# A change to a kernel

A Trainium2 kernel in raw Bass. Each change is traced through the code before it is run; then its result is given, and at the end why.

## The inputs

From the reference program:

~~~python
kernel_name = 'mk_gnn_ffn_d2_gnn_r8_a9b782'
~~~

The reference program's inputs, by name, type and shape:

~~~text
x: float32 [6250, 256]
src: int32 [206250]
dst: int32 [206250]
edge_type_16: int32 [206250]
edge_weight: float32 [206250]
edge_weight1: float32 [206250, 1]
L0_gnn_weight: float32 [16, 256, 256]
L0_ffn_attention_mask: float32 [8, 1, 1, 512]
L0_ffn_wr: float32 [256, 1]
L0_ffn_br: float32 [1]
L0_ffn_w1: float32 [256, 1024]
L0_ffn_b1: float32 [1024]
L0_ffn_w2: float32 [1024, 256]
L0_ffn_b2: float32 [256]
L1_gnn_W1: float32 [256, 256]
L1_gnn_b1: float32 [256]
L1_gnn_W2: float32 [256, 256]
L1_gnn_b2: float32 [256]
L1_ffn_Wg: float32 [256, 8]
L1_ffn_bg: float32 [8]
L1_ffn_bias: float32 [8]
L1_ffn_W1: float32 [8, 256, 512]
L1_ffn_b1: float32 [8, 512]
L1_ffn_W2: float32 [8, 512, 256]
L1_ffn_b2: float32 [8, 256]
~~~

## The kernel

This version passes the check below. Parts that the changes do not touch are left out, as marked.

~~~python
from contextlib import ExitStack
import concourse.bass as bass
from concourse import mybir
ALU = mybir.AluOpType
ACT = mybir.ActivationFunctionType
F32 = mybir.dt.float32
I32 = mybir.dt.int32
BF16 = mybir.dt.bfloat16
AX_X = mybir.AxisListType.X
P = 128
N = 6250
D = 256
# ... lines 13 to 15 left out
EXPERTS, EHID = 8, 512
BLOCKS = -(-N // P)
NPAD = BLOCKS * P
KD = D // P
TG = 11
SLOTS = 3
STEP_EDGES = SLOTS * TG * P
STEPS = -(-E // STEP_EDGES)
GROUPS = STEPS * SLOTS
EPAD = STEPS * STEP_EDGES
WIN = 64
WINDOWS = NPAD // WIN
ACC_COLS = NPAD + WIN
# ... lines 29 to 31 left out
HC = HIDDEN // P
EC = EHID // P
KEEP = max(1, N // 2) - 1
LANE_TILES = GROUPS * TG
PASS_TILES = SLOTS * TG
BATCH = CH // WINDOWS
SIZES = [BATCH, PASS_TILES % BATCH] + [BATCH] * (PASS_TILES // BATCH - 1)
SPLITS = [(sum(SIZES[:k]), n) for k, n in enumerate(SIZES)]
# ... lines 40 to 55 stand in the diff
    table0 = nc.dram_tensor("table0", (NPAD * RELS, D), F32, kind="Internal").ap()
# ... lines 57 to 63 stand in the diff
    with ctx:
        def sb(name, shape, dt=F32):
# ... lines 66 to 70 left out
        acc = sb("acc", [P, KD, ACC_COLS])
# ... lines 72 to 74 left out
        ew1_sb = arena[:, 0:EXPERTS * KD * EHID].rearrange("p (e k n) -> p e k n", e=EXPERTS, k=KD)
        ew2_sb = arena[:, EXPERTS * KD * EHID:].rearrange("p (e c n) -> p e c n", e=EXPERTS, c=EC)
# ... lines 77 to 82 left out
        at = [0]
# ... lines 84 to 88 left out
        zeros_rec = borrow(BTILES * REC)
# ... lines 90 to 107 left out
        bonehot = onehot_all[:, 0:STEP_TILES * WIN].rearrange("p (s t w) -> p s t w", s=BSLOTS, t=BG)
        inb = onehot_all[:, 0:PASS_TILES * WINDOWS // 2].bitcast(BF16).rearrange("p (t b) -> p t b", b=WINDOWS)
        bring = ringf[:, 0:STEP_TILES * D].rearrange("p (s t d) -> p s t d", s=BSLOTS, t=BG)
# ... lines 111 to 116 left out
        w2_sb = sb("w2_sb", [P, HC, D])
# ... lines 118 to 121 left out
        gw_sb = sb("gw_sb", [P, 2, KD, D])
        gb_sb = sb("gb_sb", [P, 2, D])
        wg_sb = sb("wg_sb", [P, KD, EXPERTS])
        gbias_sb = sb("gbias_sb", [P, 2, EXPERTS])
        gsum_sb = sb("gsum_sb", [P, EXPERTS])
        eb1_sb = sb("eb1_sb", [P, EXPERTS * EC])
        eb2_sb = sb("eb2_sb", [EXPERTS, D])
        ident = sb("ident", [P, P])
        ones = sb("ones", [P, P])
        before = sb("before", [P, P])
        iota_w = sb("iota_w", [P, WIN])
        wbase = sb("wbase", [P, WINDOWS])
        desc = sb("desc", [P, EXPERTS])
# ... lines 135 to 147 left out
        mv = sb("mv", [P, MB, 2])
        std = sb("std", [P, MB])
        rstd = sb("rstd", [P, MB])
        h = sb("h", [P, D])
        xb = sb("xb", [P, D])
        hT = sb("hT", [P, 2, KD * P])
        accs = sb("accs", [P, KD * P])
        base = sb("base", [P, D])
        hid = sb("hid", [P, HC * P])
        y1 = sb("y1", [P, D])
# ... lines 158 to 161 left out
        window_made = ringf[0:1, 2048:2048 + BTILES].bitcast(I32)
        window_of = w1_sb[:, :, :].rearrange("p k n -> p (k n)")[0:1, 0:BTILES].bitcast(I32)
        hin, x3, addT, mulT = xa[:, 0, :], xa[:, 1, :], accs, base
        g8 = sb("g8", [P, 8, EXPERTS])
# ... lines 166 to 172 stand in the diff
        cnt = sb("cnt", [P, 1])
        srch = sb("srch", [P, 8])
        ps_seg = [pb(f"ps_seg{s}") for s in range(SLOTS)]
        ps_t = pb("ps_t")
# ... lines 177 to 182 stand in the diff
        s_w = sem("s_wrel_in")
        s_c = sem("s_consts_in")
# ... lines 185 to 205 left out
                "acc": [sem(f"l{L}_window_added{s}") for s in range(SLOTS)],
# ... lines 207 to 209 left out
        c_rows, c_zero, c_zeroed = sem("c_rows_in"), sem("c_zeros_made"), sem("c_records_zeroed")
# ... lines 211 to 217 left out
        b_in, b_oh, b_rows = ([sem(f"b_{n}{s}") for s in range(BSLOTS)] for n in ("records", "onehots", "rows"))
        b_mm, b_add = sem("b_summed"), sem("b_added")
        d0 = {n: sem(f"d0_{n}") for n in
              ("accs", "trA", "x_in", "x1", "bs", "mv", "std", "rstd", "h", "base", "out", "trH", "hT", "rt",
               "w", "wts", "hid", "gelu", "y", "y1", "yw")}
        q_v, q_mm = sem("select_step"), sem("select_counted")
        m_in = [sem(f"m_base_in{q}") for q in range(2)]
        m_out = [sem(f"m_out{q}") for q in range(2)]
# ... lines 226 to 232 stand in the diff
                eng.wait_ge(signal, value)
        def hold(eng):
            eng.nop(nofuse=True)
        def both_ways0(eng, early, group_work, window_work, block_work):
            with eng.If(early):
# ... lines 238 to 240 left out
                with eng.Fori(2, STEPS) as i:
                    group_work(i)
                    block_work(i - 1)
                block_work(BLOCKS - 1)
            with eng.Else():
                window_work()
# ... lines 247 to 269 stand in the diff
        def early_flag1(eng):
            eng.wait_ge(c_bflag, 1)
            return eng.value_load(bflag[0:1, 0:1], min_val=0, max_val=1)
        @block.sync
        def _(sp):
            def load_x(b, q):
                wait(sp, a_h, b - 1)
                sp.dma_start(xa[:, q, :], x[bass.ds(b * P, P), :]).then_inc(a_x[q], 16)
# ... lines 278 to 280 left out
            load_x(0, 0)
            load_x(1, 1)
# ... lines 283 to 289 stand in the diff
                (b1_sb[:, :], b1), (b2_sb[:, :], b2.partition_broadcast(P)),
                (wr_sb[:, :], wr), (br_sb[:, :], br.partition_broadcast(P)),
                (gw_sb[:, 0, :, :], gw1t.rearrange("(k p) n -> p k n", p=P)),
                (gw_sb[:, 1, :, :], gw2t.rearrange("(k p) n -> p k n", p=P)),
# ... lines 294 to 297 left out
            ):
                sp.dma_start(dst, src).then_inc(s_c, 16)
# ... lines 300 to 324 left out
            def block0(b):
                wait(sp, d0["x1"], b)
                sp.dma_start(xb[:, :], x[bass.ds(b * P, P), :]).then_inc(d0["x_in"], 16)
            def block1(b):
                wait(sp, d1["tr1"], b)
                sp.dma_start(hin, table1[bass.ds(b * P, P), :]).then_inc(d1["h_in"], 16)
                wait(sp, d1["x3"], b)
                sp.dma_start(xb[:, :], x2_d[bass.ds(b * P, P), :]).then_inc(d1["x_in"], 16)
# ... lines 333 to 361 left out
            def load_records(i, s):
                wait(sp, b_rows[s], 16 * BG * i)
                wait(sp, b_oh[s], i)
# ... lines 365 to 367 left out
            def load_record_step(i):
                for s in range(BSLOTS):
                    load_records(i, s)
            sp.wait_ge(c_out[0], 16 * PASS_TILES * (BLOCKS // 2 + 1))
            sp.wait_ge(c_out[1], 16 * PASS_TILES * (BLOCKS // 2))
# ... lines 373 to 391 stand in the diff
            pool.iota(iota_w[:, :], [[1, WIN]], base=0, channel_multiplier=0,
                      allow_small_or_imprecise_dtypes=True).then_inc(s_k, 1)
            pool.iota(wbase[:, :], [[WIN, WINDOWS]], base=0, channel_multiplier=0,
# ... lines 395 to 399 left out
            pool.iota(kf[:, 7, :], [[P, BLOCKS]], base=0, channel_multiplier=1,
                      allow_small_or_imprecise_dtypes=True).then_inc(s_k, 1)
            pool.iota(bcount[:, 0, :], [[1, WINDOWS]], base=0, channel_multiplier=0,
# ... lines 403 to 409 stand in the diff
            pool.wait_ge(s_k, 10)
            pool.affine_select(out=ident[:, :], in_=ident[:, :], compare_op=ALU.not_equal, fill=1.0, base=0,
                               pattern=[[-1, P]], channel_multiplier=1).then_inc(s_k, 1)
            pool.affine_select(out=before[:, :], in_=before[:, :], compare_op=ALU.is_ge, fill=1.0, base=0,
                               pattern=[[-1, P]], channel_multiplier=1).then_inc(s_k, 1)
            pool.wait_ge(s_span, 3)
            pool.partition_all_reduce(spanr[:, :, :].rearrange("p a g -> p (a g)"),
                                      span[:, :, :].rearrange("p a g -> p (a g)"), P,
                                      bass.bass_isa.ReduceOp.max).then_inc(s_spanr, 1)
            def scatter(i, q):
                wait(pool, c_rec, 4 * (i + 1))
                hold(pool)
# ... lines 422 to 428 stand in the diff
                scatter(2 * j + 2, 0)
# ... lines 430 to 455 left out
            def record_group(i):
                for s in range(BSLOTS):
                    wait(pool, b_in[s], 16 * (i + 1))
                    if not isinstance(i, int):
                        pool.wait_ge(b_mm, 2 * BSLOTS * (i - 1) + 2 * s + 2)
                    hold(pool)
                    for t in range(BG):
                        pool.indirect_dma_start(bring[:, s, t, :], None, table1,
                                                bass.IndirectOffsetOnAxis(ap=rec_in[:, s, t, 0:1], axis=0)
                                                ).then_inc(b_rows[s], 16)
# ... lines 466 to 471 left out
        def _(dve):
# ... lines 473 to 631 left out
                table_and_places(2 * j + 1, 1, j)
# ... lines 633 to 639 stand in the diff
            def make_idx(s):
                dve.scalar_tensor_tensor(out=idx[:, s, :], in0=eint[:, s, 0, :], scalar=float(RELS),
                                         in1=eint[:, s, 1, :], op0=ALU.mult,
                                         op1=ALU.add).then_inc(l0["idx"][s], 1)
            def prepare(i, s):
# ... lines 645 to 647 left out
                dve.tensor_scalar(drel[:, s, :], eint[:, s, 2, :], gmin[:, bass.ds(SLOTS * i + s, 1)], None,
                                  ALU.subtract).then_inc(l0["rel"][s], 1)
                wait(dve, l0["rel"][s], i + 1)
                wait(dve, l0["mm"][s], i)
                for t in range(TG):
                    ins = dve.tensor_scalar(onehot[:, s, t, :], iota_w[:, :], drel[:, s, t:t + 1],
# ... lines 654 to 666 left out
            def all_windows():
                dve.memset(cnt[:, :], 0.0).then_inc(l0["gmm"], 1)
                dve.memset(srch[:, :], 0.0).then_inc(l0["gacc"], 1)
                with dve.Fori(0, GROUPS) as g:
# ... lines 671 to 673 left out
                    with dve.Fori(0, WINDOWS) as w:
                        k = g * WINDOWS + w
                        dve.wait_ge(l0["gmm"], k + 1)
                        dve.tensor_scalar(drel[:, 0, :], eint[:, 0, 2, :], wbase[:, bass.ds(w, 1)], None,
                                          ALU.subtract).then_inc(l0["rel"][0], 1)
                        dve.wait_ge(l0["rel"][0], k + 1)
                        for t in range(TG):
                            ins = dve.tensor_scalar(onehot[:, 0, t, :], iota_w[:, :], drel[:, 0, t:t + 1],
                                                    ewt[:, 0, t:t + 1], ALU.is_equal, ALU.mult)
                        ins.then_inc(l0["goh"], 1)
                        dve.wait_ge(l0["gmm"], k + 2)
                        dve.wait_ge(l0["gacc"], k + 1)
                        cols = acc[:, :, bass.ds(w * WIN, WIN)]
                        dve.tensor_tensor(cols, cols,
# ... lines 688 to 703 stand in the diff
                wait(dve, d0["trA"], b)
                dve.tensor_copy(accs[:, :].rearrange("p (k c) -> p k c", k=KD), blk).then_inc(d0["accs"], 1)
                dve.wait_ge(d0["trA"], b + 1)
                dve.wait_ge(d0["x_in"], 16 * (b + 1))
# ... lines 708 to 714 stand in the diff
                dve.wait_ge(d0["rt"], b + 1)
                wait(dve, d0["yw"], b)
                dve.tensor_scalar(wcol[:, :], ps_m[:, 0:1], br_sb[:, 0:1], None, ALU.add).then_inc(d0["w"], 1)
                dve.wait_ge(d0["w"], b + 1)
                dve.tensor_copy(wts[:, bass.ds(b, 1)], wcol[:, :]).then_inc(d0["wts"], 1)
                dve.wait_ge(d0["y"], b + 1)
                dve.tensor_tensor(y1[:, :], ps_y[:, 0:D], b2_sb[:, :], ALU.add).then_inc(d0["y1"], 1)
                dve.wait_ge(d0["y1"], b + 1)
                dve.tensor_scalar(blk, y1[:, :].rearrange("p (k c) -> p k c", k=KD), wcol[:, 0:1], None,
                                  ALU.mult).then_inc(d0["yw"], 1)
# ... lines 725 to 801 left out
            for t in range(BATCHES):
# ... lines 803 to 818 left out
                for m in range(MB):
                    dve.wait_ge(m_bs, t * MB + m + 1)
                    dve.bn_aggr(mv[:, m, :], st6[:, m, :]).then_inc(m_mv, 1)
                dve.wait_ge(m_std, t + 1)
                dve.reciprocal(rstd[:, :], std[:, :]).then_inc(m_rstd, 1)
                dve.wait_ge(m_rstd, t + 1)
                for m in range(MB):
                    dve.tensor_scalar(hb[:, m, :], bb[:, m, :], mv[:, m, 0:1], rstd[:, m:m + 1],
# ... lines 827 to 894 stand in the diff
                    dve.wait_ge(b_mm, 2 * BSLOTS * (i - 1) + 2 * s + 2)
                for t in range(BG):
# ... lines 897 to 945 stand in the diff
                act.wait_ge(a_mv, b + 1)
                hold(act)
                act.activation(std[:, 0:1], mv[:, 0, 1:2], ACT.Sqrt, bias=eps_c[:, 0:1]).then_inc(a_std, 1)
            def copy_hT(b, q):
# ... lines 950 to 952 left out
                act.activation(hT[:, q, :], ps_t[:, 0:D], ACT.Copy).then_inc(a_hT, 1)
# ... lines 954 to 982 left out
            def block_std(v, b):
# ... lines 984 to 997 stand in the diff
                    hold(act)
                    for c in range(4 * q, 4 * q + 4):
                        act.activation(hid[:, c * P:(c + 1) * P], ps_h[q][:, (c % 4) * P:(c % 4 + 1) * P],
# ... lines 1001 to 1035 stand in the diff
            pe.wait_ge(s_kv, 3)
            def transpose_block(src, dst, done):
                for k in range(KD):
                    ins = pe.transpose(dst[:, k * P:(k + 1) * P], src[:, k * P:(k + 1) * P], ident[:, :])
                ins.then_inc(done, 1)
# ... lines 1041 to 1121 left out
            def block0(b):
                pe.wait_ge(d0["accs"], b + 1)
                wait(pe, d0["w"], b)
                transpose_block(accs, ps_t[:, 0:D], d0["trA"])
                pe.wait_ge(d0["h"], b + 1)
                wait(pe, d0["hT"], b)
                transpose_block(h, ps_t[:, D:2 * D], d0["trH"])
                pe.wait_ge(d0["hT"], b + 1)
                for k in range(KD):
                    ins = pe.matmul(ps_m[:, 0:1], hT[:, 0, k * P:(k + 1) * P], wr_sb[:, k:k + 1],
                                    start=(k == 0), stop=(k == KD - 1))
                ins.then_inc(d0["rt"], 1)
                wait(pe, d0["gelu"], HC * b)
                for q in range(2):
                    for c in range(4 * q, 4 * q + 4):
                        for k in range(KD):
                            ins = pe.matmul(ps_h[q][:, (c % 4) * P:(c % 4 + 1) * P],
                                            w1_sb[:, k, c * P:(c + 1) * P], hT[:, 0, k * P:(k + 1) * P],
                                            start=(k == 0), stop=(k == KD - 1))
                    ins.then_inc(d0["hid"], 1)
                wait(pe, d0["y1"], b)
                for c in range(HC):
                    pe.wait_ge(d0["gelu"], HC * b + c + 1)
# ... lines 1145 to 1197 stand in the diff
            for half in range(2):
                step[0] += 1
                for k in range(16):
                    step[0] += 2
                    pe.wait_ge(q_v, step[0])
                    pe.matmul(ps_m[:, 0:1], ones[:, :], cnt[:, :], start=True, stop=True).then_inc(q_mm, 1)
                    step[0] += 3
                step[0] += 4 if half == 0 else 2
            pe.wait_ge(q_v, step[0])
            pe.matmul(ps_m[:, 0:1], ones[:, :], cnt[:, :], start=True, stop=True).then_inc(q_mm, 1)
            pe.wait_ge(q_v, step[0] + 2)
            pe.matmul(ps_m[:, P:P + BLOCKS], ones[:, :], kf[:, 3, :], start=True, stop=True)
            pe.matmul(ps_m[:, 2 * P:2 * P + BLOCKS], before[:, :], kf[:, 3, :], start=True,
# ... lines 1211 to 1231 stand in the diff
    from concourse import mybir as _mybir
    from concourse.bass_utils import run_bass_kernel_spmd
# ... lines 1234 to 1241 left out
    src, rel, dst = (by_group(a(n), f) for n, f in (("src", 0), ("edge_type_16", 0), ("dst", N - 1)))
# ... lines 1243 to 1267 left out
~~~

## The check

Each version is built for the chip and then run in the instruction-level simulator with its race detector on. The run must end, and the outputs must be finite and agree with the reference within bounds. A version can fail by a data race, a semaphore race, a deadlock, NaN or inf, wrong values, a read of memory that it has not written, or a refusal by the build. The simulator fills memory that was never written with NaN and refuses most reads of bytes that still belong to an earlier tile.

## Change 1, to the kernel above

~~~diff
--- before.py
+++ after.py
@@ -40,16 +40,19 @@
 NSPLIT = len(SPLITS)
 BG, BSLOTS = 8, 4
 STEP_TILES = BG * BSLOTS
-LAG = 4
+UNITS = 8
+UTILES = STEP_TILES // UNITS
+LAG = 5
 BSTEPS = 54
 BTILES = BSTEPS * STEP_TILES
 REC = 3
 MB = 7
 BATCHES = BLOCKS // MB
+assert UNITS == EXPERTS and UNITS == 2 * BSLOTS
 EPS = 1e-5
 BIG = 1e30
 GATE_STEPS = 16
-assert BTILES >= LANE_TILES + WINDOWS and BSTEPS == BLOCKS + LAG + 1
+assert BTILES >= LANE_TILES + WINDOWS and BSTEPS == BLOCKS + LAG
 assert STEPS == BLOCKS and BLOCKS % 2 == 1 and BLOCKS % MB == 0
 def gnn_kernel(nc, x, edge_ints, dst_lanes, src_lanes, norm0, norm1_lanes, wrel, wr, br, w1, b1, w2, b2,
                gw1t, gb1, gw2t, gb2, wg, bg, gbias, ew1, eb1, ew2, eb2, out):
@@ -57,7 +60,7 @@
     table1 = nc.dram_tensor("table1", (NPAD, D), F32, kind="Internal").ap()
     base_d = nc.dram_tensor("base_d", (NPAD, D), F32, kind="Internal").ap()
     x2_d = nc.dram_tensor("x2_d", (NPAD, D), F32, kind="Internal").ap()
-    records = nc.dram_tensor("records", (BTILES * P, REC), I32, kind="Internal").ap()
+    records = nc.dram_tensor("records", ((BTILES + STEP_TILES) * P, REC), I32, kind="Internal").ap()
     windows_d = nc.dram_tensor("windows_d", (1, BTILES), I32, kind="Internal").ap()
     table0_rows = table0.rearrange("(n r) d -> n (r d)", r=RELS)
     ctx = ExitStack()
@@ -166,7 +169,8 @@
         gs = sb("gs", [P, 8])
         cTs = sb("cTs", [EXPERTS, P])
         ex = sb("ex", [P, 1])
-        o = z[:, 0:D]
+        w2f = w2_sb[:, :, :].rearrange("p c n -> p (c n)")
+        o, first_o, gates = w2f[:, 0:D], w2f[:, D:2 * D], w2f[:, 2 * D:2 * D + EXPERTS]
         key = y1[:, 0:4 * BLOCKS].bitcast(I32).rearrange("p (a b) -> p a b", a=4)
         kf = sb("kf", [P, 8, BLOCKS])
         sel = sb("sel", [P, BLOCKS])
@@ -177,6 +181,7 @@
         ps_m = ps_t
         ps_y2 = [pb("ps_y0"), pb("ps_y1")]
         ps_y = ps_y2[0]
+        ps_g = ps_seg[2]
         ps_h = [pb("ps_h0"), pb("ps_h1")]
         ps_count, ps_place, ps_tot = ps_y2[0], ps_h[1], ps_y2[1]
         t_banks = [ps_seg[0], ps_seg[1], ps_seg[2], ps_h[0]]
@@ -226,7 +231,7 @@
         m_x2, m_bs, m_mv, m_std, m_rstd, m_h = (sem(f"m_{n}") for n in ("x2", "bs", "mv", "std", "rstd", "h"))
         d1 = {n: sem(f"d1_{n}") for n in
               ("h_in", "x_in", "tr1", "add", "mul", "g", "z", "zl", "zs", "x3", "bs", "mv", "std", "rstd", "h",
-               "trH", "hT", "lg", "gate", "exp", "ct", "cts", "b2", "o0", "hid", "relu", "y", "o", "out")}
+               "trH", "hT", "hT2", "lg", "gate", "exp", "ct", "cts", "b2", "o0", "gates", "hid", "relu", "y", "o", "out")}
         block = ctx.enter_context(nc.Block())
         def wait(eng, signal, value):
             if not isinstance(value, int) or value > 0:
@@ -247,23 +252,23 @@
                 block_work(0)
                 with eng.Fori(1, BLOCKS) as b:
                     block_work(b)
-        def both_ways1(eng, early, group_work, block_work):
-            group_work(0)
+        def both_ways1(eng, early, step):
+            step(0, True, None, None)
             with eng.If(early):
                 with eng.Fori(1, LAG) as i:
-                    group_work(i)
-                group_work(LAG)
-                block_work(0)
-                with eng.Fori(LAG + 1, LAG + BLOCKS) as i:
-                    group_work(i)
-                    block_work(i - LAG)
-                group_work(BSTEPS - 1)
+                    step(i, True, None, None)
+                step(LAG, True, 0, None)
+                step(LAG + 1, True, 1, 0)
+                with eng.Fori(LAG + 2, BSTEPS) as i:
+                    step(i, True, i - LAG, i - LAG - 1)
             with eng.Else():
                 with eng.Fori(1, BSTEPS) as i:
-                    group_work(i)
-                block_work(0)
-                with eng.Fori(1, BLOCKS) as b:
-                    block_work(b)
+                    step(i, True, None, None)
+                step(None, False, 0, None)
+                step(None, False, 1, 0)
+                with eng.Fori(2, BLOCKS) as b:
+                    step(None, False, b, b - 1)
+            step(None, False, None, BLOCKS - 1)
         def early_flag0(eng):
             eng.wait_ge(s_win, 1)
             return eng.value_load(flag[0:1, 0:1], min_val=0, max_val=1)
@@ -283,7 +288,10 @@
             for k in range(KD):
                 sp.dma_start(wrel_sb[:, k, :], wrel[k].rearrange("p r o -> p (r o)")).then_inc(s_w, 16)
             sp.wait_ge(c_zero, 1)
-            sp.dma_start(records.rearrange("(p n) r -> p (n r)", p=P), zeros_rec.bitcast(I32)).then_inc(c_zeroed, 16)
+            sp.dma_start(records[0:BTILES * P, :].rearrange("(p n) r -> p (n r)", p=P),
+                         zeros_rec.bitcast(I32)).then_inc(c_zeroed, 16)
+            sp.dma_start(records[BTILES * P:, :].rearrange("(p n) r -> p (n r)", p=P),
+                         zeros_rec[:, 0:STEP_TILES * REC].bitcast(I32)).then_inc(c_zeroed, 16)
             for dst, src in (
                 (w1_sb[:, :, :], w1.rearrange("(k p) n -> p k n", p=P)),
                 (w2_sb[:, :, :], w2.rearrange("(c p) n -> p c n", p=P)),
@@ -373,19 +381,19 @@
             load_record_step(0)
             sp.wait_ge(m_out[0], 32 * ((BATCHES + 1) // 2))
             sp.wait_ge(m_out[1], 32 * (BATCHES // 2))
+            block1(0)
             with sp.If(early_flag1(sp)):
-                with sp.Fori(1, LAG + 2) as i:
+                with sp.Fori(1, LAG + 1) as i:
                     load_record_step(i)
-                block1(0)
-                with sp.Fori(LAG + 1, LAG + BLOCKS) as i:
-                    load_record_step(i + 1)
+                with sp.Fori(LAG + 1, BSTEPS) as i:
+                    load_record_step(i)
                     block1(i - LAG)
             with sp.Else():
                 with sp.Fori(1, BSTEPS) as i:
                     load_record_step(i)
-                block1(0)
                 with sp.Fori(1, BLOCKS) as b:
                     block1(b)
+            load_record_step(BSTEPS)
             sp.wait_ge(d1["out"], 16 * BLOCKS)
         @block.gpsimd
         def _(pool):
@@ -403,7 +411,7 @@
                       allow_small_or_imprecise_dtypes=True).then_inc(s_k, 1)
             pool.iota(z[:, 0:BTILES // 4], [[1, BTILES // 4]], base=0, channel_multiplier=0,
                       allow_small_or_imprecise_dtypes=True).then_inc(s_k, 1)
-            pool.iota(kf[:, 6, :], [[STEP_TILES, BLOCKS]], base=STEP_TILES * (LAG + 1), channel_multiplier=0,
+            pool.iota(kf[:, 6, :], [[STEP_TILES, BLOCKS]], base=STEP_TILES * LAG, channel_multiplier=0,
                       allow_small_or_imprecise_dtypes=True).then_inc(s_k, 1)
             pool.memset(ident[:, :], 0.0).then_inc(s_k, 1)
             pool.memset(before[:, :], 0.0).then_inc(s_k, 1)
@@ -422,7 +430,7 @@
                 for t in range(PASS_TILES):
                     pool.indirect_dma_start(records, bass.IndirectOffsetOnAxis(ap=place_i[:, q, t:t + 1], axis=0),
                                             rec_out[:, q, t, :], None).then_inc(c_out[q], 16)
-            pool.wait_ge(c_zeroed, 16)
+            pool.wait_ge(c_zeroed, 32)
             scatter(0, 0)
             with pool.Fori(0, BLOCKS // 2) as j:
                 scatter(2 * j + 1, 1)
@@ -633,7 +641,7 @@
             table_and_places(BLOCKS - 1, 0, BLOCKS // 2)
             dve.wait_ge(s_c, 16 * N_CONSTS)
             dve.tensor_tensor(gsum_sb[:, :], gbias_sb[:, 0, :], gbias_sb[:, 1, :], ALU.add).then_inc(s_kv, 1)
-            dve.wait_ge(c_zeroed, 16)
+            dve.wait_ge(c_zeroed, 32)
             dve.wait_ge(c_rec, 4 * BLOCKS)
             dve.memset(acc[:, :, :], 0.0).then_inc(s_ra, 1)
             dve.wait_ge(s_ra, 1)
@@ -688,16 +696,17 @@
                                           ps_seg[0][:, 0:KD * WIN].rearrange("p (k w) -> p k w", k=KD),
                                           ALU.add).then_inc(l0["gacc"], 1)
                 dve.wait_ge(l0["gacc"], GROUPS * WINDOWS + 1)
-            def block_norm(v, b, src, scratch_h):
+            def norm_stats(v, b, src):
                 dve.bn_stats(st6[:, 0, :], src).then_inc(v["bs"], 1)
                 dve.wait_ge(v["bs"], b + 1)
                 hold(dve)
                 dve.bn_aggr(mv[:, 0, :], st6[:, 0, :]).then_inc(v["mv"], 1)
+            def norm_apply(v, b, src, to):
                 dve.wait_ge(v["std"], b + 1)
                 dve.reciprocal(rstd[:, 0:1], std[:, 0:1]).then_inc(v["rstd"], 1)
                 dve.wait_ge(v["rstd"], b + 1)
                 wait(dve, v["trH"], b)
-                dve.tensor_scalar(scratch_h, src, mv[:, 0, 0:1], rstd[:, 0:1],
+                dve.tensor_scalar(to, src, mv[:, 0, 0:1], rstd[:, 0:1],
                                   ALU.subtract, ALU.mult).then_inc(v["h"], 1)
             def block0(b):
                 blk = acc[:, :, bass.ds(b * P, P)]
@@ -708,7 +717,8 @@
                 wait(dve, d0["base"], b)
                 dve.tensor_tensor(z[:, 0:D], ps_t[:, 0:D], xb[:, :], ALU.add).then_inc(d0["x1"], 1)
                 dve.wait_ge(d0["x1"], b + 1)
-                block_norm(d0, b, z[:, 0:D], h[:, :])
+                norm_stats(d0, b, z[:, 0:D])
+                norm_apply(d0, b, z[:, 0:D], h[:, :])
                 dve.wait_ge(d0["h"], b + 1)
                 wait(dve, d0["out"], 16 * b)
                 dve.tensor_tensor(base[:, :], z[:, 0:D], h[:, :], ALU.add).then_inc(d0["base"], 1)
@@ -827,68 +837,84 @@
                                       ALU.subtract, ALU.mult).then_inc(m_h, 1)
             dve.memset(acc[:, :, :], 0.0).then_inc(s_ra, 1)
             dve.wait_ge(s_ra, 2)
-            def block1(b):
-                blk = acc[:, :, bass.ds(b * P, P)]
-                psT = ps_t[:, 0:D].rearrange("p (k c) -> p k c", k=KD)
-                dve.wait_ge(d1["tr1"], b + 1)
-                wait(dve, d1["g"], b)
-                dve.tensor_tensor(addT[:, :].rearrange("p (k c) -> p k c", k=KD), psT, blk,
-                                  ALU.add).then_inc(d1["add"], 1)
-                dve.tensor_tensor(mulT[:, :].rearrange("p (k c) -> p k c", k=KD), psT, blk,
-                                  ALU.mult).then_inc(d1["mul"], 1)
-                dve.wait_ge(d1["g"], b + 1)
-                wait(dve, d1["out"], 16 * b)
-                dve.tensor_tensor(z[:, :], ps_y[:, :], gb_sb[:, :, :].rearrange("p a d -> p (a d)"),
-                                  ALU.add).then_inc(d1["z"], 1)
-                dve.wait_ge(d1["z"], b + 1)
-                dve.scalar_tensor_tensor(out=z[:, :], in0=z[:, :], scalar=0.01, in1=z[:, :], op0=ALU.mult,
-                                         op1=ALU.max).then_inc(d1["zl"], 1)
-                dve.wait_ge(d1["zl"], b + 1)
-                dve.tensor_tensor(y1[:, :], z[:, D:2 * D], z[:, 0:D], ALU.add).then_inc(d1["zs"], 1)
-                dve.wait_ge(d1["zs"], b + 1)
-                dve.wait_ge(d1["x_in"], 16 * (b + 1))
-                dve.tensor_tensor(x3[:, :], y1[:, :], xb[:, :], ALU.add).then_inc(d1["x3"], 1)
-                dve.wait_ge(d1["x3"], b + 1)
-                block_norm(d1, b, x3[:, :], h[:, :])
-                n = [0]
-                def gate(ins):
-                    n[0] += 1
-                    ins.then_inc(d1["gate"], 1)
-                    dve.wait_ge(d1["gate"], GATE_STEPS * b + n[0])
-                G, M1, OH1, G2, M2, OH2, C1, C = (g8[:, j, :] for j in range(8))
-                V0, R1, V1, R2, DL, DEN, G1, G2W = (gs[:, j:j + 1] for j in range(8))
+            def node_work(b, e):
+                if e == 0:
+                    blk = acc[:, :, bass.ds(b * P, P)]
+                    psT = ps_t[:, 0:D].rearrange("p (k c) -> p k c", k=KD)
+                    dve.wait_ge(d1["tr1"], b + 1)
+                    wait(dve, d1["g"], b)
+                    dve.tensor_tensor(addT[:, :].rearrange("p (k c) -> p k c", k=KD), psT, blk,
+                                      ALU.add).then_inc(d1["add"], 1)
+                    dve.tensor_tensor(mulT[:, :].rearrange("p (k c) -> p k c", k=KD), psT, blk,
+                                      ALU.mult).then_inc(d1["mul"], 1)
+                if e == 2:
+                    dve.wait_ge(d1["g"], b + 1)
+                    wait(dve, d1["zs"], b)
+                    dve.tensor_tensor(z[:, :], ps_g[:, :], gb_sb[:, :, :].rearrange("p a d -> p (a d)"),
+                                      ALU.add).then_inc(d1["z"], 1)
+                    dve.wait_ge(d1["z"], b + 1)
+                    dve.scalar_tensor_tensor(out=z[:, :], in0=z[:, :], scalar=0.01, in1=z[:, :], op0=ALU.mult,
+                                             op1=ALU.max).then_inc(d1["zl"], 1)
+                    dve.wait_ge(d1["zl"], b + 1)
+                    dve.tensor_tensor(y1[:, :], z[:, D:2 * D], z[:, 0:D], ALU.add).then_inc(d1["zs"], 1)
+                    dve.wait_ge(d1["zs"], b + 1)
+                    dve.wait_ge(d1["x_in"], 16 * (b + 1))
+                    dve.tensor_tensor(x3, y1[:, :], xb[:, :], ALU.add).then_inc(d1["x3"], 1)
+                    dve.wait_ge(d1["x3"], b + 1)
+                    norm_stats(d1, b, x3)
+                if e == 3:
+                    norm_apply(d1, b, x3, h[:, :])
+                if e == 5:
+                    gates_a(b)
+                if e == 6:
+                    gates_b(b)
+                if e == 7:
+                    dve.wait_ge(d1["ct"], b + 1)
+                    dve.tensor_copy(cTs[:, :], ps_m[0:EXPERTS, P:2 * P]).then_inc(d1["cts"], 1)
+            def gate(b, n, ins):
+                ins.then_inc(d1["gate"], 1)
+                dve.wait_ge(d1["gate"], GATE_STEPS * b + n)
+            G, M1, OH1, G2, M2, OH2, C1, C = (g8[:, j, :] for j in range(8))
+            V0, R1, V1, R2, DL, DEN, G1, G2W = (gs[:, j:j + 1] for j in range(8))
+            def gates_a(b):
                 dve.wait_ge(d1["lg"], b + 1)
-                gate(dve.tensor_tensor(G, ps_m[:, 0:EXPERTS], gsum_sb[:, :], ALU.add))
-                gate(dve.tensor_reduce(V0, G, AX_X, ALU.max))
-                gate(dve.scalar_tensor_tensor(out=M1, in0=G, scalar=V0, in1=desc[:, :], op0=ALU.is_equal,
-                                              op1=ALU.mult))
-                gate(dve.tensor_reduce(R1, M1, AX_X, ALU.max))
-                gate(dve.tensor_scalar(OH1, desc[:, :], R1, None, ALU.is_equal))
-                gate(dve.scalar_tensor_tensor(out=G2, in0=OH1, scalar=-BIG, in1=G, op0=ALU.mult, op1=ALU.add))
-                gate(dve.tensor_reduce(V1, G2, AX_X, ALU.max))
-                gate(dve.scalar_tensor_tensor(out=M2, in0=G2, scalar=V1, in1=desc[:, :], op0=ALU.is_equal,
-                                              op1=ALU.mult))
-                gate(dve.tensor_reduce(R2, M2, AX_X, ALU.max))
-                gate(dve.tensor_scalar(OH2, desc[:, :], R2, None, ALU.is_equal))
-                gate(dve.tensor_tensor(DL, V1, V0, ALU.subtract))
+                gate(b, 1, dve.tensor_tensor(G, ps_m[:, 0:EXPERTS], gsum_sb[:, :], ALU.add))
+                gate(b, 2, dve.tensor_reduce(V0, G, AX_X, ALU.max))
+                gate(b, 3, dve.scalar_tensor_tensor(out=M1, in0=G, scalar=V0, in1=desc[:, :], op0=ALU.is_equal,
+                                                    op1=ALU.mult))
+                gate(b, 4, dve.tensor_reduce(R1, M1, AX_X, ALU.max))
+                gate(b, 5, dve.tensor_scalar(OH1, desc[:, :], R1, None, ALU.is_equal))
+                gate(b, 6, dve.scalar_tensor_tensor(out=G2, in0=OH1, scalar=-BIG, in1=G, op0=ALU.mult,
+                                                    op1=ALU.add))
+                gate(b, 7, dve.tensor_reduce(V1, G2, AX_X, ALU.max))
+                gate(b, 8, dve.scalar_tensor_tensor(out=M2, in0=G2, scalar=V1, in1=desc[:, :], op0=ALU.is_equal,
+                                                    op1=ALU.mult))
+                gate(b, 9, dve.tensor_reduce(R2, M2, AX_X, ALU.max))
+                gate(b, 10, dve.tensor_scalar(OH2, desc[:, :], R2, None, ALU.is_equal))
+                gate(b, 11, dve.tensor_tensor(DL, V1, V0, ALU.subtract))
+            def gates_b(b):
                 dve.wait_ge(d1["exp"], b + 1)
-                gate(dve.tensor_scalar(DEN, ex[:, :], 1.0, None, ALU.add))
-                gate(dve.reciprocal(G1, DEN))
-                gate(dve.tensor_tensor(G2W, G1, ex[:, :], ALU.mult))
-                gate(dve.tensor_scalar(C1, OH1, G1, None, ALU.mult))
-                gate(dve.scalar_tensor_tensor(out=C, in0=OH2, scalar=G2W, in1=C1, op0=ALU.mult, op1=ALU.add))
-                assert n[0] == GATE_STEPS
-                dve.wait_ge(d1["ct"], b + 1)
-                dve.tensor_copy(cTs[:, :], ps_m[0:EXPERTS, P:2 * P]).then_inc(d1["cts"], 1)
+                gate(b, 12, dve.tensor_scalar(DEN, ex[:, :], 1.0, None, ALU.add))
+                gate(b, 13, dve.reciprocal(G1, DEN))
+                gate(b, 14, dve.tensor_tensor(G2W, G1, ex[:, :], ALU.mult))
+                gate(b, 15, dve.tensor_scalar(C1, OH1, G1, None, ALU.mult))
+                gate(b, 16, dve.scalar_tensor_tensor(out=C, in0=OH2, scalar=G2W, in1=C1, op0=ALU.mult,
+                                                     op1=ALU.add))
+            def hand_over(b):
                 dve.wait_ge(d1["b2"], b + 1)
-                dve.tensor_tensor(o, x3[:, :], ps_m[:, D:2 * D], ALU.add).then_inc(d1["o0"], 1)
-                dve.wait_ge(d1["o0"], b + 1)
-                for e in range(EXPERTS):
-                    dve.wait_ge(d1["y"], EXPERTS * b + e + 1)
-                    wait(dve, d1["o"], EXPERTS * b + e)
-                    dve.scalar_tensor_tensor(out=o, in0=ps_y2[e % 2][:, 0:D],
-                                             scalar=g8[:, 7, e:e + 1], in1=o, op0=ALU.mult,
-                                             op1=ALU.add).then_inc(d1["o"], 1)
+                wait(dve, d1["o"], EXPERTS * b)
+                dve.tensor_tensor(first_o, x3, ps_m[:, D:2 * D], ALU.add).then_inc(d1["o0"], 1)
+                dve.tensor_copy(gates, C).then_inc(d1["gates"], 1)
+            def add_expert(b, e):
+                if e == 0:
+                    dve.wait_ge(d1["o0"], b + 1)
+                    dve.wait_ge(d1["gates"], b + 1)
+                    wait(dve, d1["out"], 16 * b)
+                dve.wait_ge(d1["y"], EXPERTS * b + e + 1)
+                wait(dve, d1["o"], EXPERTS * b + e)
+                dve.scalar_tensor_tensor(out=o, in0=ps_y2[e % 2][:, 0:D], scalar=gates[:, e:e + 1],
+                                         in1=first_o if e == 0 else o, op0=ALU.mult,
+                                         op1=ALU.add).then_inc(d1["o"], 1)
             def prepare_records(i, s):
                 wait(dve, b_in[s], 16 * (i + 1))
                 if not isinstance(i, int) or i > 0:
@@ -897,49 +923,37 @@
                     ins = dve.tensor_scalar(bonehot[:, s, t, :], iota_w[:, :], rec_in[:, s, t, 1:2].bitcast(F32),
                                             rec_in[:, s, t, 2:3].bitcast(F32), ALU.is_equal, ALU.mult)
                 ins.then_inc(b_oh[s], 1)
+            regs = [dve.alloc_register(f"window{t}") for t in range(UTILES)]
             def add_tiles(i, u):
-                for t in range(BG // 2):
-                    m = STEP_TILES * i + BG // 2 * u + t
-                    at = dve.value_load(window_of[0:1, bass.ds(m, 1)], min_val=0, max_val=NPAD - WIN)
-                    if t == 0:
-                        dve.wait_ge(b_mm, 2 * BSLOTS * i + u + 1)
-                    wait(dve, b_add, m)
-                    cols = acc[:, :, bass.ds(at, WIN)]
+                m = STEP_TILES * i + UTILES * u
+                dve.load(regs, window_of[0:1, bass.ds(m, UTILES)])
+                starts = [dve.snap(r, min_val=0, max_val=NPAD - WIN) for r in regs]
+                dve.wait_ge(b_mm, UNITS * i + u + 1)
+                for t in range(UTILES):
+                    wait(dve, b_add, m + t)
+                    cols = acc[:, :, bass.ds(starts[t], WIN)]
                     dve.tensor_tensor(cols, cols, ps_seg[u % 2][:, t * KD * WIN:(t + 1) * KD * WIN]
                                       .rearrange("p (k w) -> p k w", k=KD), ALU.add).then_inc(b_add, 1)
-            def add_slot(i, s):
-                add_tiles(i, 2 * s)
-                add_tiles(i, 2 * s + 1)
-            def record_group(i):
-                for s in range(BSLOTS):
-                    add_slot(i, s)
-                    prepare_records(i + 1, s)
-                dve.wait_ge(b_add, STEP_TILES * (i + 1))
+            def step1(i, tiles, node, expert):
+                if node is not None and tiles:
+                    dve.wait_ge(b_add, STEP_TILES * i)
+                for e in range(UNITS):
+                    if node is not None:
+                        node_work(node, e)
+                    if tiles:
+                        add_tiles(i, e)
+                        if e % 2:
+                            prepare_records(i + 1, e // 2)
+                    if expert is not None and e >= 1:
+                        add_expert(expert, e - 1)
+                if expert is not None:
+                    add_expert(expert, EXPERTS - 1)
+                if node is not None:
+                    hand_over(node)
             dve.wait_ge(c_wback, 16)
             for s in range(BSLOTS):
                 prepare_records(0, s)
-            for s in range(BSLOTS):
-                add_slot(0, s)
-                prepare_records(1, s)
-            dve.wait_ge(b_add, STEP_TILES)
-            with dve.If(early_flag1(dve)):
-                with dve.Fori(1, LAG + 1) as i:
-                    record_group(i)
-                block1(0)
-                with dve.Fori(LAG + 1, LAG + BLOCKS) as i:
-                    record_group(i)
-                    block1(i - LAG)
-                for s in range(BSLOTS):
-                    add_slot(BSTEPS - 1, s)
-            with dve.Else():
-                with dve.Fori(1, BSTEPS - 1) as i:
-                    record_group(i)
-                for s in range(BSLOTS):
-                    add_slot(BSTEPS - 1, s)
-                dve.wait_ge(b_add, STEP_TILES * BSTEPS)
-                block1(0)
-                with dve.Fori(1, BLOCKS) as b:
-                    block1(b)
+            both_ways1(dve, early_flag1(dve), step1)
         @block.scalar
         def _(act):
             def std_a(b):
@@ -984,14 +998,12 @@
                 act.wait_ge(v["mv"], b + 1)
                 hold(act)
                 act.activation(std[:, 0:1], mv[:, 0, 1:2], ACT.Sqrt, bias=eps_c[:, 0:1]).then_inc(v["std"], 1)
-            def block_hT(v, b, used, uses):
-                act.wait_ge(v["trH"], b + 1)
-                wait(act, v[used], uses * b)
-                hold(act)
-                act.activation(hT[:, 0, :], ps_t[:, D:2 * D], ACT.Copy).then_inc(v["hT"], 1)
             def block0(b):
                 block_std(d0, b)
-                block_hT(d0, b, "hid", 2)
+                act.wait_ge(d0["trH"], b + 1)
+                wait(act, d0["hid"], 2 * b)
+                hold(act)
+                act.activation(hT[:, 0, :], ps_t[:, D:2 * D], ACT.Copy).then_inc(d0["hT"], 1)
                 wait(act, d0["y"], b)
                 for q in range(2):
                     act.wait_ge(d0["hid"], 2 * b + q + 1)
@@ -1001,35 +1013,53 @@
                                        ACT.Gelu_apprx_tanh, bias=b1_sb[:, c:c + 1]).then_inc(d0["gelu"], 1)
                 act.wait_ge(d0["base"], b + 1)
                 act.dma_start(base_d[bass.ds(b * P, P), :], base[:, :]).then_inc(d0["out"], 16)
-            def block1(b):
-                block_std(d1, b)
-                block_hT(d1, b, "hid", EXPERTS)
-                act.wait_ge(d1["gate"], GATE_STEPS * b + 11)
+            def step1(i, tiles, node, expert):
+                if expert is not None:
+                    act.wait_ge(d1["hT"], expert + 1)
+                    wait(act, d1["hid"], EXPERTS * expert)
+                    hold(act)
+                    act.activation(hT[:, 0, :], hT[:, 1, :], ACT.Copy).then_inc(d1["hT2"], 1)
+                for e in range(UNITS):
+                    if expert is not None:
+                        relu(expert, e)
+                    if node is not None:
+                        node_work(node, e)
+                if expert is not None:
+                    act.wait_ge(d1["o"], EXPERTS * (expert + 1))
+                    act.dma_start(out[bass.ds(expert * P, P), :], o).then_inc(d1["out"], 16)
+            def node_work(b, e):
+                if e == 2:
+                    block_std(d1, b)
+                if e == 4:
+                    act.wait_ge(d1["trH"], b + 1)
+                    wait(act, d1["hT2"], b)
+                    wait(act, d1["lg"], b)
+                    hold(act)
+                    act.activation(hT[:, 1, :], ps_t[:, D:2 * D], ACT.Copy).then_inc(d1["hT"], 1)
+                if e == 5:
+                    act.wait_ge(d1["gate"], GATE_STEPS * b + 11)
+                    hold(act)
+                    act.activation(ex[:, :], gs[:, 4:5], ACT.Exp).then_inc(d1["exp"], 1)
+            def relu(b, e):
+                act.wait_ge(d1["hid"], EXPERTS * b + e + 1)
+                wait(act, d1["y"], EXPERTS * b + max(e - 1, 0))
                 hold(act)
-                act.activation(ex[:, :], gs[:, 4:5], ACT.Exp).then_inc(d1["exp"], 1)
-                for e in range(EXPERTS):
-                    act.wait_ge(d1["hid"], EXPERTS * b + e + 1)
-                    if e >= 2:
-                        act.wait_ge(d1["y"], EXPERTS * b + e - 1)
-                    else:
-                        wait(act, d1["y"], EXPERTS * b)
-                    hold(act)
-                    for c in range(EC):
-                        ins = act.activation(hid[:, (e % 2) * EHID + c * P:(e % 2) * EHID + (c + 1) * P],
-                                             ps_h[e % 2][:, c * P:(c + 1) * P], ACT.Relu,
-                                             bias=eb1_sb[:, e * EC + c:e * EC + c + 1])
-                    ins.then_inc(d1["relu"], 1)
-                act.wait_ge(d1["o"], EXPERTS * (b + 1))
-                act.dma_start(out[bass.ds(b * P, P), :], o).then_inc(d1["out"], 16)
-            def layer(block_work):
-                block_work(0)
-                with act.Fori(1, BLOCKS) as b:
-                    block_work(b)
-            layer(block0)
+                for c in range(EC):
+                    ins = act.activation(hid[:, (e % 2) * EHID + c * P:(e % 2) * EHID + (c + 1) * P],
+                                         ps_h[e % 2][:, c * P:(c + 1) * P], ACT.Relu,
+                                         bias=eb1_sb[:, e * EC + c:e * EC + c + 1])
+                ins.then_inc(d1["relu"], 1)
+            block0(0)
+            with act.Fori(1, BLOCKS) as b:
+                block0(b)
             for t in range(BATCHES):
                 act.wait_ge(m_mv, MB * (t + 1))
                 act.activation(std[:, :], mv[:, :, 1], ACT.Sqrt, bias=eps_c[:, 0:1]).then_inc(m_std, 1)
-            layer(block1)
+            step1(None, False, 0, None)
+            step1(None, False, 1, 0)
+            with act.Fori(2, BLOCKS) as b:
+                step1(None, False, b, b - 1)
+            step1(None, False, None, BLOCKS - 1)
         @block.tensor
         def _(pe):
             pe.wait_ge(s_k, 12)
@@ -1145,53 +1175,78 @@
                     ins = pe.matmul(ps_y[:, 0:D], hid[:, c * P:(c + 1) * P], w2_sb[:, c, :],
                                     start=(c == 0), stop=(c == HC - 1))
                 ins.then_inc(d0["y"], 1)
-            def block1(b):
-                pe.wait_ge(d1["h_in"], 16 * (b + 1))
-                wait(pe, d1["o0"], b)
-                transpose_block(hin, ps_t[:, 0:D], d1["tr1"])
-                pe.wait_ge(d1["mul"], b + 1)
-                wait(pe, d1["o"], EXPERTS * b)
-                for a, left in enumerate((addT, mulT)):
+            def node_work(b, e):
+                if e == 0:
+                    pe.wait_ge(d1["h_in"], 16 * (b + 1))
+                    wait(pe, d1["o0"], b)
+                    transpose_block(hin, ps_t[:, 0:D], d1["tr1"])
+                if e == 2:
+                    pe.wait_ge(d1["mul"], b + 1)
+                    wait(pe, d1["z"], b)
+                    for a, left in enumerate((addT, mulT)):
+                        for k in range(KD):
+                            ins = pe.matmul(ps_g[:, a * D:(a + 1) * D], left[:, k * P:(k + 1) * P],
+                                            gw_sb[:, a, k, :], start=(k == 0), stop=(k == KD - 1))
+                    ins.then_inc(d1["g"], 1)
+                if e == 4:
+                    pe.wait_ge(d1["h"], b + 1)
+                    transpose_block(h, ps_t[:, D:2 * D], d1["trH"])
+                if e == 5:
+                    pe.wait_ge(d1["hT"], b + 1)
                     for k in range(KD):
-                        ins = pe.matmul(ps_y[:, a * D:(a + 1) * D], left[:, k * P:(k + 1) * P],
-                                        gw_sb[:, a, k, :], start=(k == 0), stop=(k == KD - 1))
-                ins.then_inc(d1["g"], 1)
-                pe.wait_ge(d1["h"], b + 1)
-                wait(pe, d1["hT"], b)
-                transpose_block(h, ps_t[:, D:2 * D], d1["trH"])
-                pe.wait_ge(d1["hT"], b + 1)
-                for k in range(KD):
-                    ins = pe.matmul(ps_m[:, 0:EXPERTS], hT[:, 0, k * P:(k + 1) * P], wg_sb[:, k, :],
-                                    start=(k == 0), stop=(k == KD - 1))
-                ins.then_inc(d1["lg"], 1)
-                def hidden(e):
-                    wait(pe, d1["relu"], EXPERTS * b + e - 1 if e >= 2 else EXPERTS * b)
-                    for c in range(EC):
-                        for k in range(KD):
-                            ins = pe.matmul(ps_h[e % 2][:, c * P:(c + 1) * P],
-                                            ew1_sb[:, e, k, c * P:(c + 1) * P], hT[:, 0, k * P:(k + 1) * P],
-                                            start=(k == 0), stop=(k == KD - 1))
-                    ins.then_inc(d1["hid"], 1)
-                def outputs(e):
-                    pe.wait_ge(d1["relu"], EXPERTS * b + e + 1)
-                    if e >= 2:
-                        pe.wait_ge(d1["o"], EXPERTS * b + e - 1)
-                    for c in range(EC):
-                        ins = pe.matmul(ps_y2[e % 2][:, 0:D],
-                                        hid[:, (e % 2) * EHID + c * P:(e % 2) * EHID + (c + 1) * P],
-                                        ew2_sb[:, e, c, :], start=(c == 0), stop=(c == EC - 1))
-                    ins.then_inc(d1["y"], 1)
-                hidden(0)
-                hidden(1)
-                pe.wait_ge(d1["gate"], GATE_STEPS * (b + 1))
-                pe.transpose(ps_m[0:EXPERTS, P:2 * P], g8[:, 7, :], ident[:, :]).then_inc(d1["ct"], 1)
-                outputs(0)
-                pe.wait_ge(d1["cts"], b + 1)
-                pe.matmul(ps_m[:, D:2 * D], cTs[:, :], eb2_sb[:, :], start=True, stop=True).then_inc(d1["b2"], 1)
-                for e in range(2, EXPERTS):
-                    hidden(e)
-                    outputs(e - 1)
-                outputs(EXPERTS - 1)
+                        ins = pe.matmul(ps_m[:, 0:EXPERTS], hT[:, 1, k * P:(k + 1) * P], wg_sb[:, k, :],
+                                        start=(k == 0), stop=(k == KD - 1))
+                    ins.then_inc(d1["lg"], 1)
+                if e == 7:
+                    pe.wait_ge(d1["gate"], GATE_STEPS * (b + 1))
+                    pe.transpose(ps_m[0:EXPERTS, P:2 * P], g8[:, 7, :], ident[:, :]).then_inc(d1["ct"], 1)
+            def hidden(b, e):
+                if e == 0:
+                    pe.wait_ge(d1["hT2"], b + 1)
+                wait(pe, d1["relu"], EXPERTS * b + max(e - 1, 0))
+                for c in range(EC):
+                    for k in range(KD):
+                        ins = pe.matmul(ps_h[e % 2][:, c * P:(c + 1) * P],
+                                        ew1_sb[:, e, k, c * P:(c + 1) * P], hT[:, 0, k * P:(k + 1) * P],
+                                        start=(k == 0), stop=(k == KD - 1))
+                ins.then_inc(d1["hid"], 1)
+            def outputs(b, e):
+                pe.wait_ge(d1["relu"], EXPERTS * b + e + 1)
+                wait(pe, d1["o"], EXPERTS * b + max(e - 1, 0))
+                for c in range(EC):
+                    ins = pe.matmul(ps_y2[e % 2][:, 0:D],
+                                    hid[:, (e % 2) * EHID + c * P:(e % 2) * EHID + (c + 1) * P],
+                                    ew2_sb[:, e, c, :], start=(c == 0), stop=(c == EC - 1))
+                ins.then_inc(d1["y"], 1)
+            def unit(i, u):
+                s = u // 2
+                if u % 2 == 0:
+                    pe.wait_ge(b_rows[s], 16 * BG * (i + 1))
+                    pe.wait_ge(b_oh[s], i + 1)
+                if not isinstance(i, int) or UNITS * i + u >= 2:
+                    pe.wait_ge(b_add, STEP_TILES * i + UTILES * (u - 1))
+                for t in range(UTILES):
+                    j = u % 2 * UTILES + t
+                    for k in range(KD):
+                        ins = pe.matmul(ps_seg[u % 2][:, (t * KD + k) * WIN:(t * KD + k + 1) * WIN],
+                                        bring[:, s, j, k * P:(k + 1) * P], bonehot[:, s, j, :],
+                                        start=True, stop=True)
+                ins.then_inc(b_mm, 1)
+            def step1(i, tiles, node, expert):
+                for e in range(UNITS):
+                    if expert is not None:
+                        hidden(expert, e)
+                    if node is not None:
+                        node_work(node, e)
+                    if tiles:
+                        unit(i, e)
+                    if expert is not None and e >= 1:
+                        outputs(expert, e - 1)
+                if node is not None:
+                    pe.wait_ge(d1["cts"], node + 1)
+                    pe.matmul(ps_m[:, D:2 * D], cTs[:, :], eb2_sb[:, :], start=True, stop=True).then_inc(d1["b2"], 1)
+                if expert is not None:
+                    outputs(expert, EXPERTS - 1)
             both_ways0(pe, early_flag0(pe), group, all_windows, block0)
             step = [9]
             done = 0
@@ -1211,21 +1266,7 @@
                       stop=True).then_inc(q_mm, 1)
             pe.wait_ge(s_ew, 32)
             pe.wait_ge(s_kv, 7)
-            def record_group(i):
-                for u in range(2 * BSLOTS):
-                    s = u // 2
-                    if u % 2 == 0:
-                        pe.wait_ge(b_rows[s], 16 * BG * (i + 1))
-                        pe.wait_ge(b_oh[s], i + 1)
-                    wait(pe, b_add, max(0, BG // 2 * (u - 1)) if isinstance(i, int) and i == 0
-                         else STEP_TILES * i + BG // 2 * (u - 1))
-                    for t in range(BG // 2):
-                        for k in range(KD):
-                            ins = pe.matmul(ps_seg[u % 2][:, (t * KD + k) * WIN:(t * KD + k + 1) * WIN],
-                                            bring[:, s, u % 2 * BG // 2 + t, k * P:(k + 1) * P],
-                                            bonehot[:, s, u % 2 * BG // 2 + t, :], start=True, stop=True)
-                    ins.then_inc(b_mm, 1)
-            both_ways1(pe, early_flag1(pe), record_group, block1)
+            both_ways1(pe, early_flag1(pe), step1)
 def kernel(**inputs):
     import numpy as np
     import concourse.bacc as bacc
~~~

### Trace

1. The diff in order.
   - Constants: UNITS=8, UTILES=4, LAG 4→5, BSTEPS stays 54. With BLOCKS=49 the assert reads 54 = 49+5.
   - `records` grows by 32·128 rows. `o`, `first_o` and `gates` become views of `w2_sb`. `ps_g = ps_seg[2]`. Semaphores `hT2` and `gates` are new.
   - `both_ways1` now calls `step(i, tiles, node, expert)`, so the expert work runs one node behind.
   - SP: a second zeroing DMA (`c_zeroed` 32), `block1(0)` before the If, and `load_record_step(BSTEPS)` last. Pool: `kf[:,6]` base is 32·LAG.
   - DVE: `norm_stats`/`norm_apply`, `node_work`, `hand_over`, `add_expert`, and register loads of four windows.
   - ACT: copy hT[:,1]→hT[:,0], `relu`, `node_work`. PE: `hidden`, `outputs`, `unit`, `node_work`.

2. Records. The first DMA fills 1728·128 rows, 1728·3=5184 words per partition. The second fills 32·128 rows from 96 words of `zeros_rec`. Both add 16, and the shown pool and DVE waits are for the total, 32. No partial count is used. SP reads rows after `c_out`, which follows the pool's wait. The slice for step 54 exists and is zero. The exact row formula of `load_records` is left out.

3. Does the extra record step hang? At step 53 `prepare_records(54, s)` waits `b_in[s]` ≥ 16·55. SP issues load 54 after `block1(48)`, which needs `tr1` ≥ 48 and `x3` ≥ 48, both from node 47 in step 52. Load 54 needs `b_rows` 16·8·54 and `b_oh` 54, from pool step 53 and from `prepare_records(53, s)` in step 52. No cycle forms on the early path.

4. Tile units. PE unit(0,2) waits `b_add` ≥ 4, which is unit 0 drained from ps_seg[0]. unit(1,0) waits 32−4=28, units 0 to 6 of step 0. DVE `add_tiles(i,u)` waits `b_mm` ≥ 8i+u+1. Each add waits `b_add` ≥ m+t, so the read-modify-writes of `acc` are serial. The last load is m=1724, four entries, inside 1728. DVE takes the flag before unit 0; PE already did that and DVE's old group 0 needed PE, so the flag is earlier.

5. Cross-engine cycle in a middle step, node b, expert b−1.
   - PE e=0 transposes after `o0` ≥ b, from the previous `hand_over`. DVE e=0 makes add and mul. PE e=2 makes g, and DVE e=2 makes z, x3 and mv.
   - ACT e=2 runs relu(2), which needs hidden(2) and y of output 0 (PE e=1), then std. DVE e=3 writes h.
   - PE e=4 transposes h, ACT e=4 copies, PE e=5 makes lg, DVE e=5 reaches gate 11, ACT e=5 makes exp, DVE e=6 reaches gate 16, PE e=7 makes ct.
   - DVE `add_expert(e−1)` needs output e−1, issued at the end of PE e. outputs(e−1) waits only for adds through e−3. At the end PE makes b2 after cts, then output 7; DVE adds 7 and hands over. Every wait points backward.

6. PSUM banks. ps_t/ps_m holds tr1, trH, lg, ct and b2. trH waits h, after DVE's mul read; lg waits hT, after ACT's read; ct waits gate 16, after G; b2 waits cts; the next tr1 waits `o0`. ps_g is rewritten after `z` ≥ b, and units use only ps_seg[0] and [1]. ps_h[e%2] waits relu 8b+e−1, and ps_y2[e%2] waits o 8b+e−1. For e=0 the wait is 8b, all of the previous block. The Trainium skill's PSUM page makes collisions a matter of bank and quadrant; each pair is separated. Accumulation groups in one bank are closed before the next `start=True`.

7. SBUF lifetimes. hT[:,1] is rewritten after `hT2` ≥ b and `lg` ≥ b; hT[:,0] after `hid` ≥ 8b. `hid` halves wait y 8b+e−1. x3 is rewritten at e=2, after `add_expert(b−1,0)` waited `o0` ≥ b at e=1. `first_o` and `gates` are rewritten after o ≥ 8b. `o` is rewritten after out ≥ 16b. C is rewritten after the `gates` wait. cTs is rewritten after the b2 wait. PE's layer-0 reads of w2_sb ended before DVE's `d0["y"]` waits. mv is reused only after lg, which implies h.

8. Is `acc` complete when node b reads it? Node b runs in step b+5 after `b_add` ≥ 32(b+5). The flag threshold is 32b+32·5, which matches. Before the change, group b+4 ended at the same count. For b=48 the count is 1696.

9. Can tiles of the same step touch the block just read? The flag keeps real tiles of block b below the threshold. Padding tiles 1696 to 1727 in step 53 add zeros into some window at or below 6208. If that window lies in cols 6144 to 6271, `add_tiles(53,0)` writes what node 48's add and mul read, with no wait on `mul` between. The values are unchanged because the addend is zero. Both sit on VectorE, whose queue the skill's tensor-engine page calls strict FIFO. The vector page's measured hazard is a read after a write, not this write after a read. The padding window's value is left out. This stays a possible same-engine concern, not a shown fault.

10. The Else path drops the final `b_add` wait of 1728. All adds but the last are waited for by the next add. Node 0 then waits `tr1`, with `prepare_records(54,3)`'s eight vector operations after the last add. An overlap would need that last add to hit block 0, which is unlikely for the last tile.

11. Tail. `step(None, False, None, 48)` runs the experts of node 48 on PE, ACT and DVE. ACT sends 49 output DMAs, so SP's wait of 16·49 is met. First trip: waits with integer 0 are skipped, and those inside `Fori` are register values.

12. Operands. `first_o`, `gates` and `o` are SBUF; `gates[:, e:e+1]` is a [P,1] scalar; each vector operation has at most one PSUM input. Four registers with bounded snaps replace the value loads.

13. Weighing. No cycle, wrong count or stale buffer is found. The riskiest new access is the acc update right behind the node's read at step 53, closed by VectorE's queue order and zero addends. Next is `first_o` one block ahead, closed by the waits on `o` and `o0`. The forecast is a pass, with a race report as the main alternative.

Verdict before the run: it passes the check (chance of passing: 70 in 100).

### Result

The version failed with a data race.

~~~text
RaceCondition: Single-core race (core 0)
WRITE(acc) without proper synchronization with prior op READ(acc) which is DVE instruction #11169, but this WRITE is only synchronized with DVE instructions through #11166.
Prior Instruction I-5468 : DVE TensorTensor out=[dt.float32@base_set:[[256, 128], [1, 256]]] in=[dt.float32@ps_t_set:[[512, 128], [1, 256]], dt.float32@acc_set:R[DVE_tmp_5466][[12672, 128], [6336, 2], [1, 128]]] op=AluOpType.mult  update:S[d1_mul]++1
Current Instruction I-5488 : DVE TensorTensor out=[dt.float32@acc_set:R[DVE_tmp_5491][[12672, 128], [6336, 2], [1, 64]]] in=[dt.float32@acc_set:R[DVE_tmp_5491][[12672, 128], [6336, 2], [1, 64]], dt.float32@ps_seg0_set:[[512, 128], [1, 128]]] op=AluOpType.add  update:S[b_added]++1
~~~

## Trying a fix

Step 9 named this pair. READ #11169 is I-5468, the `d1["mul"]` product; WRITE I-5488 is an `add_tiles` update, synchronized only through #11166. A wait on `mul` must separate them. Step 10's dropped `b_add` wait in the Else path is mended too.

~~~diff
--- before.py
+++ after.py
@@ -848,4 +848,5 @@
                     dve.tensor_tensor(mulT[:, :].rearrange("p (k c) -> p k c", k=KD), psT, blk,
                                       ALU.mult).then_inc(d1["mul"], 1)
+                    dve.wait_ge(d1["mul"], b + 1)
                 if e == 2:
                     dve.wait_ge(d1["g"], b + 1)
@@ -936,6 +937,6 @@
                                       .rearrange("p (k w) -> p k w", k=KD), ALU.add).then_inc(b_add, 1)
             def step1(i, tiles, node, expert):
-                if node is not None and tiles:
-                    dve.wait_ge(b_add, STEP_TILES * i)
+                if node is not None:
+                    dve.wait_ge(b_add, STEP_TILES * i if tiles else STEP_TILES * BSTEPS)
                 for e in range(UNITS):
                     if node is not None:
~~~

`mul` rises once per node, so b + 1 is reached by the product just issued, which follows the `add` read in the same queue; both reads then precede every later update. In the Else path all 32·54 = 1728 additions stand before node 0. Neither adds a cycle. Other vector buffers appear separated by existing waits. A second race hidden behind this one, perhaps in a left-out line, is the main risk. Chance of passing: 84 in 100.

The patched version passed the check.

The run confirms that the two waits together pass the check. It does not test the Else wait alone, so that hunk is not proven, and the patched version was not run on a chip. The wait on `mul` cures the reported race and gives up the overlap of the first `acc` update with the end of the product. It could also stand before `add_tiles(i, e)`, at `e == 0`, in steps with tiles.

## Why change 1 failed

On this check, VectorE's queue order does not order a write to `acc` after a read; the message shows it. Before the change, `block1` waited for `d1["g"]` right after both reads, and PE raised it after `mul`. On a chip harm is not shown: the Trainium skill's VectorE page measures stale reads after writes, not a write after a read, and the columns are register-held.

The trace in hindsight. Step 9 found the right pair of instructions and the missing wait on `mul`, then closed it with VectorE's FIFO queue and a zero addend. It assumed that the race detector accepts program order on one engine and judges by values. The printed code argues otherwise: `add_tiles` itself has `wait(dve, b_add, m + t)` between VectorE adds, and `gate` waits after each VectorE instruction passed to it.

The step also limited the concern to step 53. The unguarded sequence stands in every step that has both a node and tiles. The message does not name the trip; the register in its read of `acc` points to the loop over nodes 2 and later. The code that sets the windows and the flag is left out, so the limit can be neither confirmed nor refuted. Step 5 moved past g at `e == 2` without comparing what the old wait protected. Step 13 then called the access closed.

Step 10 saw the dropped `b_add` wait in the Else path, which the patched version restores. Its word "unlikely" has no printed support: the last tile may be padding, and step 9 itself says that the window of the padding is left out. The reported pair, tiles directly after a node's mul, points to the early path, so Else was likely not run. There the eight instructions of `prepare_records(54, 3)` follow the last add; the skill's vector page reports that one intervening instruction removed the stale read.

To carry over. When a block is split and its parts are interleaved with other work on one engine, list every wait that moved later and check whether a write now stands between an earlier read of that buffer and the wait that covered it. Same-engine queue order did not satisfy this race detector.
